# A change to a kernel

A Trainium2 kernel in raw Bass. Each change is traced through the code before it is run; then its result is given, and at the end why.

## The inputs

From the reference program:

~~~python
kernel_name = 'mk_adaln_d1_jaxref_r8_2d99ca'
_drawn_inputs = setup_inputs
def setup_inputs(seed: int=0):
    np.random.seed(seed)
    _w = jnp.asarray
    def _L0_attn_setup():
        import jax, jax.numpy as jnp
        import numpy as np
        B, S, D = (2, 256, 128)
        H = 16
        DK = 128
        DV = 128
        EPS = 1e-05
        key = jax.random.key(seed)
        k1, k2, k3, k4 = jax.random.split(key, 4)
        x = jax.random.normal(k1, (B, S, D), dtype=jnp.float32)
        Wq = jax.random.normal(k2, (DK, D), dtype=jnp.float32) * 0.02
        Wk = jax.random.normal(k3, (DK, D), dtype=jnp.float32) * 0.02
        Wv = jax.random.normal(k4, (DV, D), dtype=jnp.float32) * 0.02
        return {'x': x, 'Wq': Wq, 'Wk': Wk, 'Wv': Wv}
    _L0_attn_in = _L0_attn_setup()
    def _L0_ffn_setup():
        import jax, jax.numpy as jnp
        import numpy as np
        B, S, D, H, E, K = (2, 256, 128, 256, 8, 2)
        key = jax.random.key(seed)
        ks = jax.random.split(key, 8)
        s_in = 1.0 / np.sqrt(D)
        s_hid = 1.0 / np.sqrt(H)
        return {'x': jax.random.normal(ks[0], (B, S, D), dtype=jnp.float32), 'w1': jax.random.normal(ks[1], (E, D, H), dtype=jnp.float32) * s_in, 'b1': jax.random.normal(ks[2], (E, H), dtype=jnp.float32) * 0.01, 'w2': jax.random.normal(ks[3], (E, D, H), dtype=jnp.float32) * s_in, 'b2': jax.random.normal(ks[4], (E, H), dtype=jnp.float32) * 0.01, 'w3': jax.random.normal(ks[5], (E, H, D), dtype=jnp.float32) * s_hid, 'b3': jax.random.normal(ks[6], (E, D), dtype=jnp.float32) * 0.01, 'gate_w': jax.random.normal(ks[7], (D, E), dtype=jnp.float32) * s_in}
    _L0_ffn_in = _L0_ffn_setup()
    _L0_c = _w((lambda *s: np.random.randn(*s).astype(np.float32) * 0.05)(16, 128))
    _L0_wmod = _w((lambda *s: np.random.randn(*s).astype(np.float32) * 0.05)(128, 6 * 128) * 128 ** (-0.5))
    _d = {'L0_attn_x': _L0_attn_in['x'], 'L0_attn_Wq': _L0_attn_in['Wq'], 'L0_attn_Wk': _L0_attn_in['Wk'], 'L0_attn_Wv': _L0_attn_in['Wv'], 'L0_ffn_w1': _L0_ffn_in['w1'], 'L0_ffn_b1': _L0_ffn_in['b1'], 'L0_ffn_w2': _L0_ffn_in['w2'], 'L0_ffn_b2': _L0_ffn_in['b2'], 'L0_ffn_w3': _L0_ffn_in['w3'], 'L0_ffn_b3': _L0_ffn_in['b3'], 'L0_ffn_gate_w': _L0_ffn_in['gate_w'], 'L0_c': _L0_c, 'L0_wmod': _L0_wmod}
    _x0 = _d['L0_attn_x']
    _d['L0_attn_x'] = jax.random.normal(jax.random.fold_in(jax.random.key(seed), 1), (16, 512, 128), dtype=_x0.dtype)
    del _x0
    return _d
def setup_inputs(seed=0):
    import zlib
    import numpy as np
    out = dict(_drawn_inputs(seed))
    spreads = {}
    factors = {'L0_attn_Wq': 8.0,
     'L0_attn_Wk': 8.0,
     'L0_attn_Wv': 8.0,
     'L0_ffn_b1': 50.381,
     'L0_ffn_b2': 53.035,
     'L0_ffn_b3': 30.673}
    for name, (base, spread) in spreads.items():
        noise = np.random.default_rng([zlib.crc32(name.encode()), seed]).standard_normal(out[name].shape)
        drawn = base * np.exp(spread * noise) if base else spread * noise
        out[name] = jnp.asarray(drawn.astype(out[name].dtype))
    for name, factor in factors.items():
        out[name] = (out[name] * factor).astype(out[name].dtype)
    return out
~~~

## The kernel

This version passes the check below. Parts that the changes do not touch are left out, as marked.

~~~python
from contextlib import ExitStack
import numpy as np
import concourse.bass as bass
from concourse import mybir
F32 = mybir.dt.float32
BF16 = mybir.dt.bfloat16
F32R = mybir.dt.float32r
U32 = mybir.dt.uint32
I32 = mybir.dt.int32
ALU = mybir.AluOpType
ACT = mybir.ActivationFunctionType
AX_X = mybir.AxisListType.X
P = 128
NB, S, D = 16, 512, 128
HEADS, DK = 16, 8
G = D // DK
TOK = S // HEADS
PARTS = 3
ROWS = PARTS * PARTS * DK
MROW = 96
QUADS = 16
STEPS = 4 * QUADS
# ... lines 23 to 25 left out
TT = S // P
E, HID = 8, 256
HC = HID // P
EPS = 1e-5
DMA = 16
# ... lines 31 to 42 left out
MISC = misc_table()
MISC_PER_STAGE = len(misc_uses(5))
def misc_index(what, b, g=0):
    if isinstance(b, int):
        return MISC[(what, b, g)]
    return (b - 5) * MISC_PER_STAGE + MISC[(what, 5, g)]
def build(nc, x, wqT, wkT, wvT, w1, b1T, w2, b2T, w3, b3, gate_w, cT, wmod, out):
    ctx = ExitStack()
    with ctx:
        def sb(name, shape, dt=F32):
            return ctx.enter_context(nc.sbuf_tensor(name, shape, dt))
# ... lines 54 to 63 left out
        x2_dram = dram("x2_dram", [NB, S, D])
        gb_dram = dram("gb_dram", [NB, D])
        ident = sb("ident", [P, P])
        ident_bf = sb("ident_bf", [P, P], BF16)
        mean_mat = sb("mean_mat", [P, P])
        neg_half = sb("neg_half", [P, TT])
# ... lines 70 to 73 left out
        w1_sb = sb("w1_sb", [P, E, HID])
        w2_sb = sb("w2_sb", [P, E, HID])
# ... lines 76 to 78 left out
        b3_sb = sb("b3_sb", [P, TT, D])
        gw_sb = sb("gw_sb", [P, E])
# ... lines 81 to 83 left out
        mod = sb("mod", [P, 6, NB])
        mod_abs = sb("mod_abs", [P, 2, NB])
        mod_sign = sb("mod_sign", [P, 2, NB])
        gb_rows = sb("gb_rows", [NB, D])
        k_land = sb("k_land", [P, G, S], BF16)
# ... lines 89 to 92 left out
        x_stats = sb("x_stats", [P, TT, 6])
        x_mv = sb("x_mv", [P, TT, 2])
        x_ve = sb("x_ve", [P, TT])
# ... lines 96 to 99 left out
        q_f = sb("q_f", [P, S])
        k_f = sb("k_f", [P, S])
        v_f = sb("v_f", [P, TT, D])
        q_rest = sb("q_rest", [P, S])
        k_rest = sb("k_rest", [P, S])
        q_parts = sb("q_parts", [P, PARTS, S], BF16)
        k_parts = sb("k_parts", [P, PARTS, S], BF16)
        neg_max = sb("neg_max", [P, 2, 16])
        max_rest = sb("max_rest", [P, 16])
        max_parts = sb("max_parts", [P, PARTS, 16], BF16)
# ... lines 110 to 120 left out
        y_mv = sb("y_mv", [P, 2])
        y_mean = sb("y_mean", [P, 1])
        y_dev = sb("y_dev", [P, 1])
        y_dev2 = sb("y_dev2", [P, 1])
        y_sq = sb("y_sq", [P, 1])
        y_ve = sb("y_ve", [P, 1])
# ... lines 127 to 130 left out
        x2_out = sb("x2_out", [P, TT, D])
        gb_all = sb("gb_all", [P, 2, D])
        f_stats = sb("f_stats", [P, TT, 6])
        f_mv = sb("f_mv", [P, TT, 2])
        f_ve = sb("f_ve", [P, TT])
        f_rstd = sb("f_rstd", [P, TT])
        f_shift = sb("f_shift", [P, TT])
        logits = sb("logits", [P, TT, E])
# ... lines 139 to 141 left out
        top_gap = sb("top_gap", [P, TT])
        top_tanh = sb("top_tanh", [P, TT])
        score = sb("score", [P, 2, TT])
        pick = sb("pick", [P, 2, TT, E])
        w_dense = [sb(f"w_dense{i}", [P, TT, 32]) for i in range(2)]
        w_rows = [sb(f"w_rows{i}", [P, P]) for i in range(2)]
        with ExitStack() as attention:
            def sb_attention(name, shape):
# ... lines 150 to 158 stand in the diff
        x2 = sb("x2", [P, 2, TT, D])
# ... lines 160 to 174 stand in the diff
        s_expert_w = sem("s_expert_w")
        s_const = sem("s_const")
        s_clear = sem("s_clear")
# ... lines 178 to 182 left out
        s_gb = sem("s_gb")
        s_gb_dram = sem("s_gb_dram")
        s_misc_full = sem("s_misc_full")
        s_misc_read = sem("s_misc_read")
        s_x_in = sem("s_x_in")
        s_x_stats = sem("s_x_stats")
        s_x_mv = sem("s_x_mv")
        s_x_ve = sem("s_x_ve")
# ... lines 191 to 194 left out
        s_split_q = [sem(f"s_split_q{i}") for i in range(4)]
        s_split_k = [sem(f"s_split_k{i}") for i in range(4)]
# ... lines 197 to 200 left out
        s_k_landed = sem("s_k_landed")
        s_q_relaid = sem("s_q_relaid")
        s_k_relaid = sem("s_k_relaid")
# ... lines 204 to 206 left out
        s_max = sem("s_max")
        s_split_max = [sem(f"s_split_max{i}") for i in range(4)]
        s_max_moved = sem("s_max_moved")
        s_b = sem("s_b")
        s_exp = sem("s_exp")
        s_pv = sem("s_pv")
        s_o = sem("s_o")
# ... lines 214 to 230 left out
        s_x2_stored = sem("s_x2_stored")
        s_w_first = sem("s_w_first")
        s_w_rest = sem("s_w_rest")
        s_h_rest = sem("s_h_rest")
        s_x2 = [sem(f"s_x2_{i}") for i in range(2)]
        s_f_stats = sem("s_f_stats")
        s_f_mv = sem("s_f_mv")
        s_f_ve = sem("s_f_ve")
        s_f_rstd = sem("s_f_rstd")
        s_f_shift = sem("s_f_shift")
        s_f_norm = sem("s_f_norm")
        s_f_full = sem("s_f_full")
        s_f_read = sem("s_f_read")
        s_top = sem("s_top")
        s_top_at = sem("s_top_at")
        s_gap = sem("s_gap")
        s_tanh = sem("s_tanh")
        s_score = sem("s_score")
        s_pick = sem("s_pick")
        s_wd = sem("s_wd")
# ... lines 251 to 256 left out
        s_fin = sem("s_fin")
        s_out = [sem(f"s_out{i}") for i in range(2)]
        block = ctx.enter_context(nc.Block())
        def over_stages(eng, stage):
            stage(0, 0)
            stage(1, 1)
# ... lines 263 to 270 stand in the diff
            return not isinstance(b, int) or b >= n
        N_CONST = 11
        def wait_apart(eng, semaphore, value):
            if isinstance(value, bass.RuntimeValue):
# ... lines 275 to 280 stand in the diff
                (wmod_sb[:].rearrange("p j c -> p (j c)"), wmod), (c_sb[:], cT),
                (wq_sb[:], wqT), (wk_sb[:], wkT), (wv_sb[:], wvT), (gw_sb[:], gate_w),
            ):
                sp.dma_start(dst, src).then_inc(s_w, DMA)
# ... lines 285 to 288 left out
            def front_store(b, what):
                if what == "x_turn":
                    wait_apart(sp, s_misc_read, misc_index("x_turn", b) + 1)
                    sp.dma_start(h_dram[b], hT[:]).then_inc(s_h_stored, DMA)
                if what == "q":
                    sp.wait_ge(s_split_q[3], b + 1)
                    for i in range(PARTS):
                        sp.dma_start(q_dram[i].rearrange("d g s -> g d s"), q_parts[:, i]).then_inc(s_q_stored, DMA)
                if what == "k":
                    sp.wait_ge(s_split_k[3], b + 1)
                    for i in range(PARTS):
                        sp.dma_start(k_dram[i].rearrange("d g s -> g d s"), k_parts[:, i]).then_inc(s_k_stored, DMA)
                if what == "v":
                    sp.wait_ge(s_misc_read, misc_index("v", b) + 1)
                    sp.dma_start(v_dram.rearrange("(t p) c -> p t c", p=P), v_f[:]).then_inc(s_v_stored, DMA)
# ... lines 304 to 312 left out
            def k_load(b):
                if later(b):
                    wait_apart(sp, s_k_relaid, 4 * b)
                sp.wait_ge(s_k_stored, (b + 1) * PARTS * DMA)
                for i in range(PARTS):
                    row = i * PARTS * DK
                    sp.dma_start(k_land[row:row + PARTS * DK], k_dram.rearrange("j d g s -> (j d) g s"))\
                        .then_inc(s_k_landed, DMA)
# ... lines 321 to 359 left out
            def x_back_load(b):
                if later(b):
                    wait_apart(sp, s_misc_read, misc_index("z_turn", b - 1) + 1)
                sp.dma_start(x_back[:], x[b].rearrange("(t p) c -> p t c", p=P)).then_inc(s_x_back, DMA)
# ... lines 364 to 370 stand in the diff
                if has(b, 0, NB - 2):
                    front_store(b + 1, "x_turn")
# ... lines 373 to 408 left out
            ):
                sp.dma_start(dst, src).then_inc(s_expert_w, DMA)
            for c in range(HC):
                sp.dma_start(w3_sb[:, :, c], w3[:, c * P:(c + 1) * P].rearrange("e p d -> p e d")).then_inc(s_expert_w, DMA)
# ... lines 413 to 442 stand in the diff
                    f_load(2 * i + par + 2, par)
# ... lines 444 to 448 left out
        def _(pool):
# ... lines 450 to 456 left out
            pool.memset(b3_sb[:], 0.0).then_inc(s_const, 1)
            pool.wait_ge(s_const, 7)
            for m in (ident, ident_bf):
                pool.affine_select(out=m[:], in_=m[:], compare_op=ALU.not_equal, fill=1.0, base=0,
# ... lines 461 to 500 stand in the diff
                    wait_apart(pool, s_pv, (b - 1) * QUADS)
                pool.tensor_copy(Vt[:, par, :, 0:DK], v_land[:]).then_inc(s_v_relaid, 1)
            def x_power(b):
                pool.wait_ge(s_x_ve, b + 1)
                pool.tensor_tensor(x_rstd[:], x_ve[:], neg_half[:], ALU.pow).then_inc(s_x_rstd, 1)
            def y_power(b):
                pool.wait_ge(s_misc_read, misc_index("var", b) + 1)
                pool.tensor_tensor(y_rstd[:], y_ve[:], neg_half[:, 0:1], ALU.pow).then_inc(s_y_rstd, 1)
            def add_h(b):
                pool.wait_ge(s_back, (b + 1) * 3 * DMA)
                pool.tensor_tensor(attn[:], num[:], den_inv[:], ALU.mult).then_inc(s_attn, 1)
                pool.wait_ge(s_attn, b + 1)
# ... lines 513 to 528 stand in the diff
                if has(b, 0, NB - 1):
                    relay_v(b, par)
                    split_max(b, 1)
                if has(b, 0, NB - 2):
                    split_k(b + 1)
                if has(b, 2, NB + 1):
                    y_power(b - 2)
# ... lines 536 to 559 stand in the diff
                ins.then_inc(s_mod_chain, 1)
# ... lines 561 to 573 left out
            def aggregate(st, mv, ve, k, s_st, s_mv, s_ve):
                wait_apart(dve, s_st, TT * (k + 1))
                for t in range(TT):
                    dve.bn_aggr(mv[:, t], st[:, t]).then_inc(s_mv, 1)
                dve.wait_ge(s_mv, TT * (k + 1))
                dve.tensor_scalar(ve[:], mv[:, :, 1], EPS, None, ALU.add).then_inc(s_ve, 1)
# ... lines 580 to 587 left out
            def front_stats(b, tiles):
                if tiles[0] == 0:
                    dve.wait_ge(s_x_in, (b + 1) * DMA)
                for t in tiles:
                    dve.bn_stats(x_stats[:, t], x_in[:, t]).then_inc(s_x_stats, 1)
            def front_norm(b, tiles):
                if tiles[0] == 0:
                    dve.wait_ge(s_x_rstd, b + 1)
                    shift_of(x_mv, x_rstd, x_shift, b, s_x_shift)
                    if later(b):
                        dve.wait_ge(s_misc_full, misc_index("x_turn", b - 1) + 1)
                normalise(x_in, x_norm, x_rstd, x_shift, tiles, s_x_norm)
            def maxima(b, r):
                g, c = r // 4, r % 4
                if c == 0 and (g >= 2 or later(b)):
                    dve.wait_ge(s_split_max[3], 4 * b + g - 1)
                for h in range(4):
                    dve.wait_ge(s_a, b * STEPS + 4 * r + h + 1)
                    dve.tensor_reduce(neg_max[:, g % 2, 4 * h + c:4 * h + c + 1], score_a[(4 * r + h) % 3][:],
                                      AX_X, ALU.max, negate=True).then_inc(s_max, 1)
            def end_inv(b):
                dve.wait_ge(s_den, (b + 1) * DMA)
                if later(b):
                    dve.wait_ge(s_inv_stored, b * DMA)
                dve.reciprocal(inv[:], den[:]).then_inc(s_inv, 1)
            def end_stats(b):
                dve.wait_ge(s_y, b + 1)
                dve.bn_stats(y_stats[:], y[:]).then_inc(s_y_stats, 1)
                wait_apart(dve, s_y_stats, b + 1)
# ... lines 617 to 623 stand in the diff
                dve.tensor_tensor(y_dev2[:], y_dev[:], y_dev[:], ALU.mult).then_inc(s_y_dev2, 1)
                dve.wait_ge(s_y_dev2, b + 1)
# ... lines 626 to 632 stand in the diff
                dve.wait_ge(s_y_scale, b + 1)
                dve.scalar_tensor_tensor(y_shift[:], y_mean[:], -1.0, y_scale[:], ALU.mult, ALU.mult)\
                    .then_inc(s_y_shift, 1)
                dve.wait_ge(s_y_shift, b + 1)
                if later(b):
                    dve.wait_ge(s_misc_full, misc_index("z_turn", b - 1) + 1)
                dve.tensor_scalar(z[:], y[:], y_scale[:], y_shift[:], ALU.mult, ALU.add).then_inc(s_z, 1)
            def end_x2(b):
                dve.wait_ge(s_misc_full, misc_index("z_turn", b) + 1)
# ... lines 642 to 681 stand in the diff
                    for t in range(TT):
                        dve.bn_stats(f_stats[:, t], x2[:, par, t]).then_inc(s_f_stats, 1)
                    aggregate(f_stats, f_mv, f_ve, b, s_f_stats, s_f_mv, s_f_ve)
                if e == 1:
# ... lines 686 to 689 left out
                    normalise(x2[:, par], f_norm, f_rstd, f_shift, range(TT), s_f_norm)
                if e == 3:
                    wait_apart(dve, s_f_read, 4 * b + 1)
# ... lines 693 to 699 stand in the diff
                        dve.max(top[:, t], logits[:, t]).then_inc(s_top, 1)
                    dve.wait_ge(s_top, TT * (b + 1))
                    if later(b):
                        dve.wait_ge(s_tanh, b)
# ... lines 704 to 706 left out
                if e == 4:
# ... lines 708 to 720 left out
# ... lines 721 to 727 stand in the diff
                    slot = HC * (e % 2) + c
                    dve.wait_ge(s_act, u + 1)
                    if e >= 2 or later(b):
                        dve.wait_ge(s_down, b * E + e - 1)
# ... lines 732 to 745 left out
            def finish(b, par):
# ... lines 747 to 749 left out
                dve.tensor_tensor(y_out[:, par], acc[:, par],
                                  gb_all[:, par].unsqueeze(1).broadcast_to([P, TT, D]), ALU.mult)\
# ... lines 752 to 768 stand in the diff
# ... lines 769 to 773 left out
        def _(act):
# ... lines 775 to 810 left out
            def relay_q(b, par, n):
# ... lines 812 to 814 left out
                act.activation(Qt[par][:, n].rearrange("p (g s) -> p g s", g=G),
                               q_land[:, :, TOK * n:TOK * n + TOK], ACT.Copy).then_inc(s_q_relaid, 1)
            def copy_o(b, g):
                act.wait_ge(s_pv, b * QUADS + 4 * g + 4)
# ... lines 819 to 824 stand in the diff
                        relay_q(b, par, len(RELAYS_AHEAD) + RELAYS_LATE.index((r, half)))
                    if (r, half) in RELAYS_AHEAD and has(b, 0, NB - 2):
                        relay_q(b + 1, 1 - par, RELAYS_AHEAD.index((r, half)))
                for r in range(QUADS):
                    middle = lambda: relay(r, 0)
                    if r < LAG and has(b, 1, NB):
                        exps(b - 1, r + QUADS - LAG, middle)
                    elif r >= LAG and has(b, 0, NB - 1):
# ... lines 833 to 839 left out
                    for q, what, db, g in misc_uses(5):
                        if q == r and what in ("x_turn", "q", "k", "v", "max_rows"):
# ... lines 842 to 847 stand in the diff
                relay_q(0, 0, k)
# ... lines 849 to 871 stand in the diff
# ... lines 872 to 876 left out
            def f_batch(b, par, ahead):
                for e in range(E):
# ... lines 879 to 886 stand in the diff
# ... lines 887 to 891 left out
        def _(pe):
# ... lines 893 to 901 left out
            def fill(what, b, g=0):
# ... lines 903 to 916 left out
                if what == "v":
                    for t in range(TT):
                        ins = pe.matmul(misc[:, P * t:P * t + P], hT[:, P * t:P * t + P], wv_sb[:],
                                        start=True, stop=True)
                if what == "max_rows":
                    pe.wait_ge(s_split_max[3], parts_ready)
                    ins = pe.transpose(misc_bf[0:PARTS * 16, 0:P], max_parts[:].rearrange("p i n -> p (i n)"),
# ... lines 924 to 937 stand in the diff
                m = b * STEPS + 4 * r + h
                if r % 4 == 0 and h == 0:
                    pe.wait_ge(s_q_relaid, HEADS * b + r + 4)
                    pe.wait_ge(s_k_relaid, 4 * b + r // 4 + 1)
# ... lines 942 to 960 left out
            def values(b, par, j):
# ... lines 962 to 965 left out
                if c == 0 and (g or later(b)):
                    pe.wait_ge(s_o, 4 * b + g)
                for h in range(4):
# ... lines 969 to 974 stand in the diff
# ... lines 975 to 980 left out
                    if r <= LAG and has(b, 1, NB):
                        values(b - 1, 1 - par, r + QUADS - LAG - 1)
                    if r > LAG and has(b, 0, NB - 1):
                        values(b, par, r - LAG - 1)
# ... lines 985 to 1018 stand in the diff
                for c in range(HC):
                    u = (b * E + e) * HC + c
                    if e or later(b):
                        pe.wait_ge(s_hid, u - 1)
                    for k, w in enumerate((w1_parts, w2_parts)):
                        for i, j in ((0, 0), (0, 1), (1, 0)):
                            ins = pe.matmul(up_bank[2 * c + k][:], w[:, i, e, P * c:P * c + P], h_parts[par][j],
                                            start=(i + j == 0), stop=(i == 1))
                    ins.then_inc(s_up, 1)
            def down(b, par, e):
# ... lines 1029 to 1032 left out
                for t in range(TT):
                    for c in range(HC):
                        ins = pe.matmul(down_bank[e % 2][:, P * t:P * t + P],
# ... lines 1036 to 1056 stand in the diff
                f_batch(2 * i, 0, True)
# ... lines 1058 to 1077 left out
~~~

## The check

Each version is built for the chip and then run in the instruction-level simulator with its race detector on. The run must end, and the outputs must be finite and agree with the reference within bounds. A version can fail by a data race, a semaphore race, a deadlock, NaN or inf, wrong values, a read of memory that it has not written, or a refusal by the build. The simulator fills memory that was never written with NaN and refuses most reads of bytes that still belong to an earlier tile.

## Change 1, to the kernel above

~~~diff
--- before.py
+++ after.py
@@ -150,9 +150,9 @@
                 return attention.enter_context(nc.sbuf_tensor(name, shape, BF16))
             Qt0 = sb_attention("Qt0", [P, HEADS, S])
             Kt0 = sb_attention("Kt0", [P, HEADS, S])
+            q_land = sb_attention("q_land", [P, G, S])
             Qt = [Qt0, sb_attention("Qt1", [P, HEADS, S])]
             Kt = [Kt0, sb_attention("Kt1", [P, HEADS, S])]
-            q_land = sb_attention("q_land", [P, G, S])
         hidden = [sb(f"hidden{i}", [P, S])[:] for i in range(4)]
         gate_act = sb("gate_act", [P, HC, S])
         acc = sb("acc", [P, 2, TT, D])
@@ -160,15 +160,19 @@
         y_out = sb("y_out", [P, 2, TT, D])
         h2T = [sb(f"h2T{i}", [P, S])[:] for i in range(2)]
         f_norm = sb("f_norm", [P, TT, D])
+        h_parts = [[sb(f"h_part{i}{j}", [P, S], F32R)[:] for j in range(2)] for i in range(2)]
         w1_parts = sb("w1_parts", [P, 2, E, HID], F32R)
         w2_parts = sb("w2_parts", [P, 2, E, HID], F32R)
-        h_parts = [[sb(f"h_part{i}{j}", [P, S], F32R)[:] for j in range(2)] for i in range(2)]
         bank = [ctx.enter_context(nc.psum_tensor(f"bank{i}", [P, S], F32)) for i in range(8)]
         score_a = bank[0:3]
         score_b = bank[3:6]
         pv_bank = bank[6]
         misc = bank[7]
         misc_bf = misc[:].bitcast(BF16)
+        def end_bank(b):
+            return pv_bank if isinstance(b, int) and b == NB - 1 else misc
+        def front_bank(b):
+            return score_a[0] if isinstance(b, int) and b == 0 else misc
         up_bank = bank[0:4]
         down_bank = bank[4:6]
         s_w = sem("s_w")
@@ -263,8 +267,10 @@
             with eng.Fori(1, NB // 2 - 1, 1) as i:
                 stage(2 * i, 0)
                 stage(2 * i + 1, 1)
-            for b in range(NB - 2, NB + 2):
+            for b in range(NB - 2, NB + 1):
                 stage(b, b % 2)
+        def b_is(b, n):
+            return isinstance(b, int) and b == n
         def has(b, first, last):
             return not isinstance(b, int) or first <= b <= last
         def later(b, n=1):
@@ -275,6 +281,20 @@
                 value = eng.to_reg(value)
             eng.wait_ge(s_const, N_CONST)
             eng.wait_ge(semaphore, value)
+        def split(eng, src, rest, parts, done, k):
+            eng.tensor_copy(parts[:, 0], src).then_inc(done[0], 1)
+            eng.wait_ge(done[0], k + 1)
+            eng.tensor_tensor(rest, src, parts[:, 0], ALU.subtract).then_inc(done[1], 1)
+            wait_apart(eng, done[1], k + 1)
+            eng.tensor_copy(parts[:, 1], rest).then_inc(done[2], 1)
+            eng.wait_ge(done[2], k + 1)
+            eng.tensor_tensor(parts[:, 2], rest, parts[:, 1], ALU.subtract).then_inc(done[3], 1)
+        def relay_k(eng, par, g):
+            eng.tensor_copy(
+                Kt[par][:].rearrange("p n q -> p (n q)").bitcast(I32)
+                .rearrange("p (n g s) -> p n g s", n=HEADS, g=G)[:, 4 * g:4 * g + 4],
+                k_land[:].rearrange("p g s -> p (g s)").bitcast(I32)
+                .rearrange("p (g n s) -> p n g s", n=HEADS, g=G)[:, 4 * g:4 * g + 4]).then_inc(s_k_relaid, 1)
         @block.sync
         def _(sp):
             for dst, src in (
@@ -364,7 +384,17 @@
             def x2_store(b):
                 wait_apart(sp, s_misc_read, misc_index("z_turn", b) + 1)
                 sp.dma_start(x2_dram[b].rearrange("(t p) c -> p t c", p=P), x2_out[:]).then_inc(s_x2_stored, DMA)
+            def f_load(b, par):
+                if later(b, 2):
+                    wait_apart(sp, s_fin, b - 1)
+                sp.dma_start(x2[:, par], x2_dram[b].rearrange("(t p) c -> p t c", p=P)).then_inc(s_x2[par], DMA)
+                sp.dma_start(gb_all[:, par], gb_dram[bass.ds(b, 1)].broadcast_to([P, D])).then_inc(s_x2[par], DMA)
             def stage(b, par):
+                if b_is(b, NB):
+                    sp.wait_ge(s_b, (NB - 1) * STEPS)
+                    sp.wait_ge(s_x2_stored, 2 * DMA)
+                    f_load(0, 0)
+                    f_load(1, 1)
                 if has(b, 1, NB):
                     max_move(b - 1, 1 - par, 3)
                     o_store(b - 1, 1 - par, 1)
@@ -413,30 +443,25 @@
             sp.wait_ge(s_const, N_CONST)
             for t in range(TT):
                 sp.dma_start(b3_sb[32 * t:32 * t + E, t], b3).then_inc(s_expert_w, DMA)
+            sp.wait_ge(s_gb, 1)
+            sp.dma_start(gb_dram, gb_rows[:]).then_inc(s_gb_dram, DMA)
+            sp.wait_ge(s_gb_dram, DMA)
             front_store(0, "x_turn")
             x_load(1)
             sp.wait_ge(s_clear, 4)
             front_store(0, "q")
+            front_store(0, "k")
             q_load(0)
+            k_load(0)
             front_store(0, "v")
-            front_store(0, "k")
-            k_load(0)
             v_load(0)
             over_stages(sp, stage)
-            def f_load(b, par):
-                if later(b, 2):
-                    wait_apart(sp, s_fin, b - 1)
-                sp.dma_start(x2[:, par], x2_dram[b].rearrange("(t p) c -> p t c", p=P)).then_inc(s_x2[par], DMA)
-                sp.dma_start(gb_all[:, par], gb_dram[bass.ds(b, 1)].broadcast_to([P, D])).then_inc(s_x2[par], DMA)
             def f_store(b, par):
                 wait_apart(sp, s_fin, b + 1)
                 sp.dma_start(out[b].rearrange("(t p) c -> p t c", p=P), y_out[:, par]).then_inc(s_out[par], DMA)
-            sp.wait_ge(s_gb, 1)
-            sp.dma_start(gb_dram, gb_rows[:]).then_inc(s_gb_dram, DMA)
-            sp.wait_ge(s_gb_dram, DMA)
+            x_back_load(NB - 1)
+            x2_store(NB - 1)
             sp.wait_ge(s_x2_stored, NB * DMA)
-            f_load(0, 0)
-            f_load(1, 1)
             with sp.Fori(0, NB // 2 - 1, 1) as i:
                 for par in range(2):
                     f_store(2 * i + par, par)
@@ -461,40 +486,28 @@
                                    pattern=[[-1, P]], channel_multiplier=1).then_inc(s_const, 1)
             for i in range(2):
                 pool.memset(w_dense[i][:], 0.0).then_inc(s_const, 1)
-            def split(src, rest, parts, done, k):
-                pool.tensor_copy(parts[:, 0], src).then_inc(done[0], 1)
-                pool.wait_ge(done[0], k + 1)
-                pool.tensor_tensor(rest, src, parts[:, 0], ALU.subtract).then_inc(done[1], 1)
-                wait_apart(pool, done[1], k + 1)
-                pool.tensor_copy(parts[:, 1], rest).then_inc(done[2], 1)
-                pool.wait_ge(done[2], k + 1)
-                pool.tensor_tensor(parts[:, 2], rest, parts[:, 1], ALU.subtract).then_inc(done[3], 1)
             def split_q(b):
                 wait_apart(pool, s_misc_read, misc_index("q", b) + 1)
                 if later(b):
                     wait_apart(pool, s_q_stored, b * PARTS * DMA)
-                split(q_f[:], q_rest[:], q_parts, s_split_q, b)
+                split(pool, q_f[:], q_rest[:], q_parts, s_split_q, b)
             def split_k(b):
                 wait_apart(pool, s_misc_read, misc_index("k", b) + 1)
                 if later(b):
                     wait_apart(pool, s_k_stored, b * PARTS * DMA)
-                split(k_f[:], k_rest[:], k_parts, s_split_k, b)
+                split(pool, k_f[:], k_rest[:], k_parts, s_split_k, b)
             def split_max(b, g):
                 gg = 4 * b + g
                 pool.wait_ge(s_max, (gg + 1) * 16)
                 if g or later(b):
                     pb, pg = (b, g - 1) if g else (b - 1, 3)
                     wait_apart(pool, s_misc_full, misc_index("max_rows", pb, pg) + 1)
-                split(neg_max[:, g % 2], max_rest[:], max_parts, s_split_max, gg)
-            def relay_k(b, par, g):
+                split(pool, neg_max[:, g % 2], max_rest[:], max_parts, s_split_max, gg)
+            def keys(b, par, g):
                 wait_apart(pool, s_k_landed, (b + 1) * PARTS * DMA)
                 if g == 0 and later(b, 2):
                     wait_apart(pool, s_b, (b - 1) * STEPS)
-                pool.tensor_copy(
-                    Kt[par][:].rearrange("p n q -> p (n q)").bitcast(I32)
-                    .rearrange("p (n g s) -> p n g s", n=HEADS, g=G)[:, 4 * g:4 * g + 4],
-                    k_land[:].rearrange("p g s -> p (g s)").bitcast(I32)
-                    .rearrange("p (g n s) -> p n g s", n=HEADS, g=G)[:, 4 * g:4 * g + 4]).then_inc(s_k_relaid, 1)
+                relay_k(pool, par, g)
             def relay_v(b, par):
                 wait_apart(pool, s_v_loaded, (b + 1) * 4 * DMA)
                 if later(b, 2):
@@ -513,16 +526,21 @@
                 if later(b):
                     pool.wait_ge(s_z, b)
                 pool.tensor_tensor(y[:], attn[:], h_back[:], ALU.add).then_inc(s_y, 1)
+            def f_power(b):
+                pool.wait_ge(s_f_ve, b + 1)
+                pool.tensor_tensor(f_rstd[:], f_ve[:], neg_half[:], ALU.pow).then_inc(s_f_rstd, 1)
             def stage(b, par):
                 if has(b, 1, NB):
                     split_max(b - 1, 3)
+                if b_is(b, NB):
+                    f_power(0)
                 if has(b, 0, NB - 2):
                     x_power(b + 1)
                 if has(b, 2, NB + 1):
                     add_h(b - 2)
                 if has(b, 0, NB - 1):
-                    relay_k(b, par, 2)
-                    relay_k(b, par, 3)
+                    keys(b, par, 2)
+                    keys(b, par, 3)
                     split_max(b, 0)
                 if has(b, 0, NB - 2):
                     split_q(b + 1)
@@ -536,24 +554,23 @@
                 if has(b, 0, NB - 1):
                     split_max(b, 2)
                 if has(b, 0, NB - 2):
-                    relay_k(b + 1, 1 - par, 0)
-                    relay_k(b + 1, 1 - par, 1)
+                    keys(b + 1, 1 - par, 0)
+                    keys(b + 1, 1 - par, 1)
             x_power(0)
-            split_q(0)
-            split_k(0)
-            relay_k(0, 0, 0)
-            relay_k(0, 0, 1)
+            pool.wait_ge(s_split_k[3], 1)
+            pool.wait_ge(s_split_q[3], 1)
+            pool.wait_ge(s_k_relaid, 2)
             over_stages(pool, stage)
-            with pool.Fori(0, NB, 1) as b:
-                pool.wait_ge(s_f_ve, b + 1)
-                pool.tensor_tensor(f_rstd[:], f_ve[:], neg_half[:], ALU.pow).then_inc(s_f_rstd, 1)
+            add_h(NB - 1)
+            f_power(1)
+            y_power(NB - 1)
+            with pool.Fori(2, NB, 1) as b:
+                f_power(b)
         @block.vector
         def _(dve):
-            for t in (q_land, k_land):
+            def clear(t):
                 dve.memset(t[:].rearrange("p g s -> p (g s)").bitcast(I32), 0).then_inc(s_clear, 1)
-            dve.memset(pv_bank[:], 0.0).then_inc(s_clear, 1)
-            dve.wait_ge(s_clear, 2)
-            dve.memset(k_land[MROW:MROW + PARTS], 1.0).then_inc(s_clear, 1)
+            clear(q_land)
             link_count = [0]
             def link(ins):
                 link_count[0] += 1
@@ -617,7 +634,7 @@
                 dve.bn_aggr(y_mv[:], y_stats[:]).then_inc(s_y_mv, 1)
             def end_dev(b):
                 dve.wait_ge(s_misc_full, misc_index("mean", b) + 1)
-                dve.tensor_copy(y_mean[:], misc[:, 0:1]).then_inc(s_misc_read, 1)
+                dve.tensor_copy(y_mean[:], end_bank(b)[:, 0:1]).then_inc(s_misc_read, 1)
                 dve.wait_ge(s_misc_read, misc_index("mean", b) + 1)
                 dve.tensor_tensor(y_dev[:], y_mv[:, 0:1], y_mean[:], ALU.subtract).then_inc(s_y_dev, 1)
                 dve.wait_ge(s_y_dev, b + 1)
@@ -626,7 +643,7 @@
                 dve.tensor_tensor(y_sq[:], y_dev2[:], y_mv[:, 1:2], ALU.add).then_inc(s_y_sq, 1)
             def end_var(b):
                 dve.wait_ge(s_misc_full, misc_index("var", b) + 1)
-                dve.tensor_scalar(y_ve[:], misc[:, 0:1], EPS, None, ALU.add).then_inc(s_misc_read, 1)
+                dve.tensor_scalar(y_ve[:], end_bank(b)[:, 0:1], EPS, None, ALU.add).then_inc(s_misc_read, 1)
             def end_z(b):
                 dve.wait_ge(s_y_rstd, b + 1)
                 dve.tensor_tensor(y_scale[:], mod[:, 2, bass.ds(b, 1)], y_rstd[:], ALU.mult).then_inc(s_y_scale, 1)
@@ -642,40 +659,8 @@
                 if later(b):
                     dve.wait_ge(s_x2_stored, b * DMA)
                 dve.wait_ge(s_x_back, (b + 1) * DMA)
-                dve.tensor_tensor(x2_out[:].rearrange("p t c -> p (t c)"), misc[:],
+                dve.tensor_tensor(x2_out[:].rearrange("p t c -> p (t c)"), end_bank(b)[:],
                                   x_back[:].rearrange("p t c -> p (t c)"), ALU.add).then_inc(s_misc_read, 1)
-            def stage(b, par):
-                for r in range(QUADS):
-                    if has(b, 0, NB - 2):
-                        if r == 0:
-                            aggregate(x_stats, x_mv, x_ve, b + 1, s_x_stats, s_x_mv, s_x_ve)
-                        if r in (1, 2):
-                            front_norm(b + 1, range(2 * r - 2, 2 * r))
-                    if r in (13, 15) and has(b, 0, NB - 3):
-                        front_stats(b + 2, range(r - 13, r - 11))
-                    if has(b, 2, NB + 1):
-                        if r == 3:
-                            end_stats(b - 2)
-                        if r == 5:
-                            end_dev(b - 2)
-                        if r == 9:
-                            end_var(b - 2)
-                        if r == 11:
-                            end_z(b - 2)
-                        if r == 12:
-                            end_x2(b - 2)
-                    if has(b, 0, NB - 1):
-                        maxima(b, r)
-                    if r == 14 and has(b, 1, NB):
-                        end_inv(b - 1)
-            front_stats(0, range(TT))
-            aggregate(x_stats, x_mv, x_ve, 0, s_x_stats, s_x_mv, s_x_ve)
-            front_norm(0, range(TT))
-            front_stats(1, range(TT))
-            over_stages(dve, stage)
-            for k, (w, parts) in enumerate(((w1_sb, w1_parts), (w2_sb, w2_parts))):
-                dve.wait_ge(s_w_first, k + 1)
-                dve.tensor_tensor(parts[:, 1], w[:], parts[:, 0].bitcast(F32), ALU.subtract).then_inc(s_w_rest, 1)
             def f_piece(b, par, e):
                 if e == 0:
                     dve.wait_ge(s_x2[par], (b - par + 2) * DMA)
@@ -693,7 +678,7 @@
                     dve.tensor_tensor(h_parts[par][1], h2T[par], h_parts[par][0].bitcast(F32), ALU.subtract)\
                         .then_inc(s_h_rest, 1)
                     dve.wait_ge(s_f_full, 4 * b + 2)
-                    dve.tensor_copy(logits[:].rearrange("p t e -> p (t e)"), misc[:, 0:TT * E])\
+                    dve.tensor_copy(logits[:].rearrange("p t e -> p (t e)"), front_bank(b)[:, 0:TT * E])\
                         .then_inc(s_f_read, 1)
                     wait_apart(dve, s_f_read, 4 * b + 2)
                     for t in range(TT):
@@ -721,7 +706,54 @@
                     dve.tensor_tensor(w_dense[par][:, :, 0:E], pick[:, 0], pick[:, 1], ALU.add).then_inc(s_wd, 1)
                 if e == 6:
                     dve.wait_ge(s_f_full, 4 * b + 4)
-                    dve.tensor_copy(acc[:, par].rearrange("p t c -> p (t c)"), misc[:]).then_inc(s_f_read, 1)
+                    dve.tensor_copy(acc[:, par].rearrange("p t c -> p (t c)"), front_bank(b)[:]).then_inc(s_f_read, 1)
+            def stage(b, par):
+                for r in range(QUADS):
+                    if has(b, 0, NB - 2):
+                        if r == 0:
+                            aggregate(x_stats, x_mv, x_ve, b + 1, s_x_stats, s_x_mv, s_x_ve)
+                        if r in (1, 2):
+                            front_norm(b + 1, range(2 * r - 2, 2 * r))
+                    if r in (13, 15) and has(b, 0, NB - 3):
+                        front_stats(b + 2, range(r - 13, r - 11))
+                    if has(b, 2, NB + 1):
+                        if r == 3:
+                            end_stats(b - 2)
+                        if r == 5:
+                            end_dev(b - 2)
+                        if r == 9:
+                            end_var(b - 2)
+                        if r == 11:
+                            end_z(b - 2)
+                        if r == 12:
+                            end_x2(b - 2)
+                    if has(b, 0, NB - 1):
+                        maxima(b, r)
+                    if r == 14 and has(b, 1, NB - 1):
+                        end_inv(b - 1)
+                    if b_is(b, NB) and 1 <= r <= E:
+                        f_piece(0, 0, r - 1)
+            front_stats(0, range(TT))
+            aggregate(x_stats, x_mv, x_ve, 0, s_x_stats, s_x_mv, s_x_ve)
+            front_norm(0, range(TT))
+            clear(k_land)
+            dve.memset(pv_bank[:], 0.0).then_inc(s_clear, 1)
+            dve.wait_ge(s_clear, 2)
+            dve.memset(k_land[MROW:MROW + PARTS], 1.0).then_inc(s_clear, 1)
+            dve.wait_ge(s_misc_read, misc_index("q", 0) + 1)
+            split(dve, q_f[:], q_rest[:], q_parts, s_split_q, 0)
+            dve.wait_ge(s_misc_read, misc_index("k", 0) + 1)
+            split(dve, k_f[:], k_rest[:], k_parts, s_split_k, 0)
+            front_stats(1, range(TT))
+            dve.wait_ge(s_k_landed, PARTS * DMA)
+            relay_k(dve, 0, 0)
+            relay_k(dve, 0, 1)
+            over_stages(dve, stage)
+            for e in range(0, E, 2):
+                for k, (w, parts) in enumerate(((w1_sb, w1_parts), (w2_sb, w2_parts))):
+                    dve.wait_ge(s_w_first, e + k + 1)
+                    dve.tensor_tensor(parts[:, 1, e:e + 2], w[:, e:e + 2], parts[:, 0, e:e + 2].bitcast(F32),
+                                      ALU.subtract).then_inc(s_w_rest, 1)
             def expert(b, par, e):
                 for c in range(HC):
                     u = (b * E + e) * HC + c
@@ -752,17 +784,23 @@
                     .then_inc(s_scaled, 1)
                 dve.wait_ge(s_scaled, b + 1)
                 dve.tensor_tensor(y_out[:, par], y_out[:, par], x2[:, par], ALU.add).then_inc(s_fin, 1)
+            def end_piece(e):
+                steps = {0: end_inv, 2: end_stats, 4: end_dev, 6: end_var, 7: end_z, E: end_x2}
+                if e in steps:
+                    steps[e](NB - 1)
             def f_batch(b, par, ahead):
                 for e in range(E):
                     expert(b, par, e)
                     if e:
                         add_expert(b, par, e - 1)
+                    if b_is(b, 0):
+                        end_piece(e)
                     if ahead:
                         f_piece(b + 1, 1 - par, e)
                 add_expert(b, par, E - 1)
                 finish(b, par)
-            for e in range(E):
-                f_piece(0, 0, e)
+                if b_is(b, 0):
+                    end_piece(E)
             f_batch(0, 0, True)
             f_batch(1, 1, True)
             with dve.Fori(1, NB // 2 - 1, 1) as i:
@@ -819,6 +857,21 @@
                 if g >= 2 or later(b):
                     act.wait_ge(s_o_stored[g % 2], (2 * b + g // 2) * 4 * DMA)
                 act.activation(o_sb[:, g % 2], pv_bank[:], ACT.Copy).then_inc(s_o, 1)
+            def f_piece(b, par, e):
+                if e == 2:
+                    act.wait_ge(s_f_full, 4 * b + 1)
+                    act.activation(h2T[par], front_bank(b)[:], ACT.Identity, bias=mod[:, 3, bass.ds(b, 1)],
+                                   scale=mod[:, 4, bass.ds(b, 1)])
+                    act.activation(h_parts[par][0], front_bank(b)[:], ACT.Identity, bias=mod[:, 3, bass.ds(b, 1)],
+                                   scale=mod[:, 4, bass.ds(b, 1)]).then_inc(s_f_read, 1)
+                if e == 4:
+                    act.wait_ge(s_gap, b + 1)
+                    if later(b):
+                        act.wait_ge(s_score, 2 * b)
+                    act.activation(top_tanh[:], top_gap[:], ACT.Tanh, scale=0.5).then_inc(s_tanh, 1)
+                if e == 5:
+                    act.wait_ge(s_f_full, 4 * b + 3)
+                    act.activation(w_rows[par][:], front_bank(b)[:, 0:P], ACT.Copy).then_inc(s_f_read, 1)
             def stage(b, par):
                 def relay(r, half):
                     if (r, half) in RELAYS_LATE and has(b, 0, NB - 1):
@@ -842,6 +895,8 @@
                             if has(b, max(0, 5 - db), NB - 1 + 5 - db):
                                 evacuate(what, b + (db - 5), g)
                     relay(r, 1)
+                    if b_is(b, NB) and 1 <= r <= E:
+                        f_piece(0, 0, r - 1)
             for what in ("x_turn", "q", "k", "v"):
                 evacuate(what, 0)
             for k in range(len(RELAYS_AHEAD)):
@@ -849,23 +904,9 @@
             over_stages(act, stage)
             act.wait_ge(s_expert_w, (4 + HC + TT) * DMA)
             act.wait_ge(s_b, NB * STEPS)
-            for w, parts in ((w1_sb, w1_parts), (w2_sb, w2_parts)):
-                act.activation(parts[:, 0], w[:], ACT.Copy).then_inc(s_w_first, 1)
-            def f_piece(b, par, e):
-                if e == 2:
-                    act.wait_ge(s_f_full, 4 * b + 1)
-                    act.activation(h2T[par], misc[:], ACT.Identity, bias=mod[:, 3, bass.ds(b, 1)],
-                                   scale=mod[:, 4, bass.ds(b, 1)])
-                    act.activation(h_parts[par][0], misc[:], ACT.Identity, bias=mod[:, 3, bass.ds(b, 1)],
-                                   scale=mod[:, 4, bass.ds(b, 1)]).then_inc(s_f_read, 1)
-                if e == 4:
-                    act.wait_ge(s_gap, b + 1)
-                    if later(b):
-                        act.wait_ge(s_score, 2 * b)
-                    act.activation(top_tanh[:], top_gap[:], ACT.Tanh, scale=0.5).then_inc(s_tanh, 1)
-                if e == 5:
-                    act.wait_ge(s_f_full, 4 * b + 3)
-                    act.activation(w_rows[par][:], misc[:, 0:P], ACT.Copy).then_inc(s_f_read, 1)
+            for e in range(0, E, 2):
+                for w, parts in ((w1_sb, w1_parts), (w2_sb, w2_parts)):
+                    act.activation(parts[:, 0, e:e + 2], w[:, e:e + 2], ACT.Copy).then_inc(s_w_first, 1)
             def expert(b, par, e):
                 for c in range(HC):
                     u = (b * E + e) * HC + c
@@ -879,8 +920,6 @@
                     expert(b, par, e)
                     if ahead:
                         f_piece(b + 1, 1 - par, e)
-            for e in range(E):
-                f_piece(0, 0, e)
             f_batch(0, 0, True)
             f_batch(1, 1, True)
             with act.Fori(1, NB // 2 - 1, 1) as i:
@@ -924,14 +963,14 @@
                                        ident_bf[:])
                 if what == "mean":
                     pe.wait_ge(s_y_mv, b + 1)
-                    ins = pe.matmul(misc[:, 0:1], mean_mat[:], y_mv[:, 0:1], start=True, stop=True)
+                    ins = pe.matmul(end_bank(b)[:, 0:1], mean_mat[:], y_mv[:, 0:1], start=True, stop=True)
                 if what == "var":
                     pe.wait_ge(s_y_sq, b + 1)
-                    ins = pe.matmul(misc[:, 0:1], mean_mat[:], y_sq[:], start=True, stop=True)
+                    ins = pe.matmul(end_bank(b)[:, 0:1], mean_mat[:], y_sq[:], start=True, stop=True)
                 if what == "z_turn":
                     pe.wait_ge(s_z, b + 1)
                     for t in range(TT):
-                        ins = pe.transpose(misc[:, P * t:P * t + P], z[:, P * t:P * t + P], ident[:])
+                        ins = pe.transpose(end_bank(b)[:, P * t:P * t + P], z[:, P * t:P * t + P], ident[:])
                 ins.then_inc(s_misc_full, 1)
             def pass_a(b, par, r, h):
                 n, c = 4 * (r // 4) + h, r % 4
@@ -969,6 +1008,35 @@
                     ins = pe.matmul(pv_bank[32 * h:32 * h + 2 * DK, :], Vt[:, par, 4 * (4 * g + h) + c], probs[:, 4 * (j % 2) + h],
                                     start=(c == 0), stop=(c == 3), tile_position=(0, 32 * h))
                 ins.then_inc(s_pv, 1)
+            def f_piece(b, par, e):
+                if e == 2:
+                    if b_is(b, 0):
+                        pe.wait_ge(s_max, NB * STEPS)
+                    elif b_is(b, 1):
+                        pe.wait_ge(s_misc_read, misc_index("mean", NB - 1))
+                    else:
+                        pe.wait_ge(s_f_read, 4 * b)
+                    pe.wait_ge(s_f_norm, TT * (b + 1))
+                    for t in range(TT):
+                        ins = pe.transpose(front_bank(b)[:, P * t:P * t + P], f_norm[:, t], ident[:])
+                    ins.then_inc(s_f_full, 1)
+                if e == 3:
+                    pe.wait_ge(s_f_read, 4 * b + 1)
+                    for t in range(TT):
+                        ins = pe.matmul(front_bank(b)[:, E * t:E * t + E], h2T[par][:, P * t:P * t + P], gw_sb[:],
+                                        start=True, stop=True)
+                    ins.then_inc(s_f_full, 1)
+                if e == 5:
+                    pe.wait_ge(s_f_read, 4 * b + 2)
+                    pe.wait_ge(s_wd, b + 1)
+                    pe.transpose(front_bank(b)[:, 0:P], w_dense[par][:].rearrange("p t e -> p (t e)"), ident[:])\
+                        .then_inc(s_f_full, 1)
+                if e == 6:
+                    pe.wait_ge(s_f_read, 4 * b + 3)
+                    for t in range(TT):
+                        ins = pe.matmul(front_bank(b)[:, P * t:P * t + P], w_rows[par][:], b3_sb[:, t],
+                                        start=True, stop=True)
+                    ins.then_inc(s_f_full, 1)
             def stage(b, par):
                 for r in range(QUADS):
                     for h in range(4):
@@ -985,34 +1053,11 @@
                     for q, what, db, g in misc_uses(5):
                         if q == r and has(b, max(0, 5 - db), NB - 1 + 5 - db):
                             fill(what, b + (db - 5), g)
+                    if b_is(b, NB) and 1 <= r <= E:
+                        f_piece(0, 0, r - 1)
             for what in ("x_turn", "q", "k", "v"):
                 fill(what, 0)
             over_stages(pe, stage)
-            def f_piece(b, par, e):
-                if e == 2:
-                    if later(b):
-                        pe.wait_ge(s_f_read, 4 * b)
-                    pe.wait_ge(s_f_norm, TT * (b + 1))
-                    for t in range(TT):
-                        ins = pe.transpose(misc[:, P * t:P * t + P], f_norm[:, t], ident[:])
-                    ins.then_inc(s_f_full, 1)
-                if e == 3:
-                    pe.wait_ge(s_f_read, 4 * b + 1)
-                    for t in range(TT):
-                        ins = pe.matmul(misc[:, E * t:E * t + E], h2T[par][:, P * t:P * t + P], gw_sb[:],
-                                        start=True, stop=True)
-                    ins.then_inc(s_f_full, 1)
-                if e == 5:
-                    pe.wait_ge(s_f_read, 4 * b + 2)
-                    pe.wait_ge(s_wd, b + 1)
-                    pe.transpose(misc[:, 0:P], w_dense[par][:].rearrange("p t e -> p (t e)"), ident[:])\
-                        .then_inc(s_f_full, 1)
-                if e == 6:
-                    pe.wait_ge(s_f_read, 4 * b + 3)
-                    for t in range(TT):
-                        ins = pe.matmul(misc[:, P * t:P * t + P], w_rows[par][:], b3_sb[:, t],
-                                        start=True, stop=True)
-                    ins.then_inc(s_f_full, 1)
             def expert(b, par, e):
                 if e == 0:
                     pe.wait_ge(s_h_rest, b + 1)
@@ -1036,21 +1081,31 @@
                                         hidden[HC * (e % 2) + c][:, P * t:P * t + P], w3_sb[:, e, c],
                                         start=(c == 0), stop=(c == HC - 1))
                 ins.then_inc(s_down, 1)
+            def end_piece(e):
+                if e == 3:
+                    pe.wait_ge(s_o, 4 * NB)
+                    fill("mean", NB - 1)
+                if e == 5:
+                    fill("var", NB - 1)
+                if e == E:
+                    fill("z_turn", NB - 1)
             def f_batch(b, par, ahead):
                 for e in range(E):
+                    if b_is(b, 0) and e % 2 == 0:
+                        pe.wait_ge(s_w_rest, e + 2)
                     expert(b, par, e)
                     if e:
                         down(b, par, e - 1)
+                    if b_is(b, 0):
+                        end_piece(e)
                     if ahead:
                         f_piece(b + 1, 1 - par, e)
                 down(b, par, E - 1)
+                if b_is(b, 0):
+                    end_piece(E)
             pe.wait_ge(s_expert_w, (4 + HC + TT) * DMA)
-            pe.wait_ge(s_w_rest, 2)
-            pe.wait_ge(s_max, NB * STEPS)
             pe.wait_ge(s_exp, NB * STEPS)
-            pe.wait_ge(s_misc_read, len(MISC))
-            for e in range(E):
-                f_piece(0, 0, e)
+            pe.wait_ge(s_f_read, 4)
             f_batch(0, 0, True)
             f_batch(1, 1, True)
             with pe.Fori(1, NB // 2 - 1, 1) as i:
~~~

### Trace

1. Hunks in order.
 - `q_land` is allocated before Qt1/Kt1; `h_parts` before `w1_parts`.
 - New `end_bank` (pv_bank for b=15) and `front_bank` (bank 0 for b=0).
 - `over_stages` ends at stage 16, not 17; new `b_is`, shared `split` and `relay_k`.
 - SP: `f_load(0)`, `f_load(1)` open stage 16; the gb_dram store comes early; k is stored before q_load; x_back_load(15) and x2_store(15) follow the stages.
 - Pool: `f_power(0)` in stage 16; batch 0's splits and first two key relays go to DVE; add_h(15), f_power(1), y_power(15) after the stages.
 - DVE: clears split; `f_piece(0,0,*)` at r=1..8 of stage 16; `w*_parts[:,1]` in four chunks; batch 15's end in `end_piece`.
 - ACT: `f_piece(0)` in stage 16, chunked `s_w_first`.
 - PE: `f_piece(0)` in stage 16, `end_piece`, `s_w_rest` waits per chunk.

2. Overlay. Does an early feed-forward write hit live attention data? Qt0 is 0–16384 bytes, Kt0 16384–32768, q_land 32768–49152, then Qt1 and Kt1 to 81920. Over them lie hidden to 8192, gate_act 12288, acc 16384, x2 20480, y_out 24576, h2T 28672, f_norm 30720, h_parts 38912, w1_parts 55296, w2_parts 71680. Batch 15 uses Qt1/Kt1. Early x2, h2T, f_norm and acc lie in Qt0/Kt0, and SP's `sp.wait_ge(s_b, (NB - 1) * STEPS)` is 960, batches 0 to 14. h_parts[0][1] is in q_land, whose last readers are batch 15's relays. PE's `pe.wait_ge(s_max, NB * STEPS)` implies every pass A, whose last wait is s_q_relaid 15·16+12+4=256. DVE writes after s_f_read 1, which follows that. w1_parts reaches Qt1, but ACT waits s_b 1024 first. Closed.

3. Startup. Does DVE now block itself? front_norm(0) needs x_power(0), Pool's first such step. Then s_clear runs 2, 3; wait 2; 4. `dve.wait_ge(s_misc_read, misc_index("q", 0) + 1)` is fed by ACT's evacuations. SP stores q and k after split_*[3]=1, loads k, and DVE's wait on s_k_landed 48 comes after both splits. Pool waits s_split_k[3], s_split_q[3] and `s_k_relaid` 2 before its own increments, so increments from two engines are ordered. The int32 relay on DVE is a same-dtype move; the Trainium skill on VectorE gives reinterpretation of bf16 as INT32 as a byte-preserving copy. Closed. The producer of s_gb stands in left-out lines; SP's early wait on it cannot be traced.

4. Stage 16 order. DVE r=1 f_piece 0 waits s_x2[0] 32, issued first by SP; s_x2_stored 32 is old. Pool: split_max(15,3), f_power(0), add_h(14). DVE r=2 consumes f_rstd, then r=3 end_stats(14). PE r=3 transposes into bank 0 after s_max 1024 and s_f_norm 4; ACT r=3 reads it; PE r=4 writes logits after s_f_read 1; DVE r=4 reads at s_f_full 2; PE r=6 at s_f_read 2; ACT r=6; PE r=7 at s_f_read 3; DVE r=7 reads at s_f_full 4. Bank 0 has no later pass A. No cycle shows.

5. end_inv(15) leaves stage 16. Could SP sit on s_inv 16 in front of a load that DVE's stage 16 needs? SP's middle lines are left out, but formerly end_inv(b-1) was at r=14, after end_x2(b-2) at r=12; an SP order with the inverse store first would already have cycled. The two f_loads precede it. DVE reaches end_inv(15) after expert(0,0,0), which needs none of SP's later work. Closed.

6. Tail. DVE e=0: end_inv(15), then f_piece(1,1,0). Pool add_h(15), then f_power(1), feeding f_piece(1,1,1) at e=1. e=2 end_stats; PE e=3 mean after s_o 64, into pv_bank; DVE e=4 end_dev; PE e=5 var; DVE e=6 end_var; Pool y_power(15); DVE e=7 end_z; PE z_turn after down(7); DVE end_x2 after finish, with x_back(15) loaded by SP. Then SP stores row 15 and loads batch 2 for batch 1's look-ahead. f_piece(1) uses misc after s_misc_read reaches the index of mean(15), all earlier uses read. Closed.

7. Weight chunks. s_w_first goes 1..8; DVE waits e+k+1: 1,2,3,4,5,6,7,8. s_w_rest goes 1..8; PE waits e+2: 2,4,6,8. expert(0) overwrites banks 0–3 after s_exp 1024 and s_f_read 4, plus s_max through f_piece. Closed.

8. Moved reads: who supplies each operand of the early f_piece? gw_sb belongs to the s_w loads, needed long before. mod is used throughout. ident and w_dense come through s_const and s_wd. gb_all is first used in finish. Then `b3_sb[:, t]` in PE's e=6:
 `ins = pe.matmul(front_bank(b)[:, P * t:P * t + P], w_rows[par][:], b3_sb[:, t],`
 Its rows are written by `sp.dma_start(b3_sb[32 * t:32 * t + E, t], b3).then_inc(s_expert_w, DMA)`. The printed waits on s_expert_w are two: `act.wait_ge(s_expert_w, (4 + HC + TT) * DMA)` and the same on PE, count 160. Both stand after `over_stages`.

9. Does anything else order those four DMAs before PE's r=7 of stage 16? PE's waits there include s_f_read 3, s_wd and s_f_norm; they lead to ACT's w_rows copy, DVE's score, Pool's f_power and SP's f_load DMA. None of these waits on s_expert_w; ACT meets its wait only after stage 16. SP issued b3 long before the f_loads, but issue order is not completion: the Trainium skill on DMA says two DMAs through one engine are not ordered and names the completion semaphore as the ordering an author has. Its strongly ordered increments per engine give a later DMA's full count some physical force, yet this is no wait on the b3 transfers' own semaphore.

10. In the old code f_piece(0,0,6) came after `pe.wait_ge(s_expert_w, ...)` on PE's own stream, so the move strips the only printed ordering edge. Lines 893–901 on PE and others are left out; a wait there cannot be excluded, though the retained later wait would then be redundant. The b3 load is small and issued some sixteen stages earlier, so in time the bytes have landed; the values should be right. The fault is the missing order between a DMA write and a PE read of b3_sb.

11. Weighing. Allocation, banks, counts and the moved tail close on printed lines. The one open access is PE's stage-16 read of b3_sb ahead of the s_expert_w wait: nothing printed orders it after the DMA write, on any schedule. A detector that follows semaphore edges should report it. The forecast is a data race; the remaining doubt is a left-out wait or credit given to a later DMA's completion.

Verdict before the run: it fails with a data race (chance of passing: 35 in 100).

### Result

The version passed the check.

## Why change 1 passed

A near version deadlocked:

~~~text
DeadlockException: Deadlock detected!
simulate(): machine quiescent with 29 timeline(s) still parked — deadlock:
  core 0 I-1503: parked on SemWait { wait: SyncWait { sync_type: semaphore, id: 112, ant_name: Some("s_misc_read"), wait_mode: sem_ge_imm, wait_value: Some(172), wait_reg: None }, receive_overhead_ns: 35 }
  core 0 I-2991: parked on SemWait { wait: SyncWait { sync_type: semaphore, id: 180, ant_name: Some("s_f_read"), wait_mode: sem_ge_imm, wait_value: Some(1), wait_reg: None }, receive_overhead_ns: 7 }
[cut]
~~~

From that version to this one:

~~~diff
--- before.py
+++ after.py
@@ -881,6 +881,4 @@
                 for r in range(QUADS):
                     middle = lambda: relay(r, 0)
-                    if b_is(b, NB) and 1 <= r <= E:
-                        f_piece(0, 0, r - 1)
                     if r < LAG and has(b, 1, NB):
                         exps(b - 1, r + QUADS - LAG, middle)
@@ -898,4 +896,6 @@
                                 evacuate(what, b + (db - 5), g)
                     relay(r, 1)
+                    if b_is(b, NB) and 1 <= r <= E:
+                        f_piece(0, 0, r - 1)
             for what in ("x_turn", "q", "k", "v"):
                 evacuate(what, 0)
~~~

The riskiest point is ACT's place in stage 16. In `f_piece(0, 0, 2)`, at r=3, it waits `s_f_full` 1. PE raises that only at the end of its own r=3, after its pass work and `fill` calls. Those can need ACT's `exps` of the same iteration.

The passing version puts ACT's call after `relay(r, 1)`, so ACT has by then done everything iteration r asks of it. PE's and DVE's calls also stand last in r. Each handoff then goes forward: PE fills, ACT raises `s_f_read`, and DVE and PE use it at r=4.

The near version made the call at the head of r, before `exps` and `evacuate`. The message shows one instruction waiting for `s_f_read` 1, which only ACT's `f_piece(0, 0, 2)` raises: likely DVE's `wait_apart(dve, s_f_read, 4 * b + 1)`. Another waits for `s_misc_read` 172. With 11 counted uses per batch (176 in all, the last three batch 15's end), that is likely Pool's `y_power(14)` waiting for DVE's `end_var(14)`, which stands at r=9 behind DVE's own wait, so it follows from the cycle. The message names no engine. ACT waits for PE while owing it work: a cycle.

The rule comes from the code: each engine's stream is in order, so a wait must not precede work that its signaller needs. The passing run settles nothing about the chip.

The trace in hindsight. Step 4 closed the cycle question by r alone ("ACT r=3 reads it", "No cycle shows") and did not check where in r the call stands against `exps` and `evacuate`. The printed hunk has it after `relay(r, 1)`, which is the closing fact.

Steps 9 to 11 went wrong on `b3_sb`; what step 8 says of the printed waits is true. Step 9 cited the strongly ordered increment and then dismissed it. The Trainium skill on DMA says such an increment lands after every earlier write from that SDMA engine, and that HWDGE uses the lowest-numbered k. The b3 load has 8 partitions, so k=8; the later `f_load` of `x2` has 128, so k=16 and covers those engines. DVE's `dve.wait_ge(s_x2[par], (b - par + 2) * DMA)` waits 32, both loads in full, and PE follows DVE through `s_f_norm`. So the read is ordered on the skill's account; how the detector credits it, no run shows. The passing version has no race there. The allocation and chunk counts recount correctly.

To carry over. When work for one handoff is interleaved into several engines' loops, check its position inside the iteration: an engine's wait must come after everything in that iteration that the signalling engine needs first. Before calling a lost wait on a DMA a race, check whether a later awaited DMA on the same queue covers the same SDMA engines.
